# A change to a kernel

A Trainium2 kernel in Tile for eight cores. Each change is traced through the code before it is run; then its result is given, and at the end why.

## The inputs

From the reference program:

~~~python
kernel_name = 'mk_adaln_d1_jaxref_r4_d3448b'
~~~

The reference program's inputs, by name, type and shape, before any split over the cores:

~~~text
L0_attn_x: bfloat16 [2, 4096, 256]
L0_attn_f_in_proj: bfloat16 [1024, 256]
L0_attn_f_conv_w: bfloat16 [512, 1, 4]
L0_attn_f_conv_b: bfloat16 [512]
L0_attn_f_x_proj: bfloat16 [96, 512]
L0_attn_f_dt_w: bfloat16 [512, 64]
L0_attn_f_dt_b: bfloat16 [512]
L0_attn_f_A_log: bfloat16 [512, 16]
L0_attn_f_D: bfloat16 [512]
L0_attn_f_out_proj: bfloat16 [256, 512]
L0_attn_b_in_proj: bfloat16 [1024, 256]
L0_attn_b_conv_w: bfloat16 [512, 1, 4]
L0_attn_b_conv_b: bfloat16 [512]
L0_attn_b_x_proj: bfloat16 [96, 512]
L0_attn_b_dt_w: bfloat16 [512, 64]
L0_attn_b_dt_b: bfloat16 [512]
L0_attn_b_A_log: bfloat16 [512, 16]
L0_attn_b_D: bfloat16 [512]
L0_attn_b_out_proj: bfloat16 [256, 512]
L0_attn_ln_g: bfloat16 [256]
L0_attn_ln_b: bfloat16 [256]
L0_ffn_w1_w: bfloat16 [1024, 256]
L0_ffn_w1_s: bfloat16 [1024]
L0_ffn_w2_w: bfloat16 [1024, 256]
L0_ffn_w2_s: bfloat16 [1024]
L0_ffn_h1_w: bfloat16 [1024, 1024]
L0_ffn_h1_s: bfloat16 [1024]
L0_ffn_h2_w: bfloat16 [1024, 1024]
L0_ffn_h2_s: bfloat16 [1024]
L0_ffn_w3_w: bfloat16 [256, 1024]
L0_ffn_w3_s: bfloat16 [256]
L0_c: bfloat16 [2, 256]
L0_wmod: bfloat16 [256, 1536]
~~~

## The kernel

This version passes the check below.

~~~python
from concourse import mybir
import concourse.bass as bass
from concourse.kernels.custom_comms.mesh import tile_mesh_allgather_device, tile_mesh_alltoall_device
F = mybir.dt.float32
BF = mybir.dt.bfloat16
ACT = mybir.ActivationFunctionType
ALU = mybir.AluOpType
ALLC = ("core_a", "core_b", "hbm")
GROUPS = [list(range(8))]
EPS = 1e-5
NCH = 8
T = 512
def input_shard_spec():
    s = {
        "L0_attn_x": ("core_a", None, None),
        "L0_c": ("core_a", None),
        "L0_ffn_w3_w": (None, ALLC),
    }
    for n in ("w1", "w2", "h1", "h2"):
        s[f"L0_ffn_{n}_w"] = (ALLC, None)
        s[f"L0_ffn_{n}_s"] = (ALLC,)
    return s
def kernel(tc, ins, outs):
    nc = tc.nc
    V, S, G, SP = nc.vector, nc.scalar, nc.gpsimd, nc.sync
    class Counted:
        cols = 0.0
        def matmul(self, out, lhsT, rhs, **k):
            n = 1
            for d in rhs.shape[1:]:
                n *= d
            self.cols += n * rhs.shape[0] / 128
            return nc.tensor.matmul(out, lhsT, rhs, **k)
    PE = Counted()
    ins = {k: v[(slice(None),) * len(v.shape)] for k, v in ins.items()}
    out = outs[0]
    x_in = ins["L0_attn_x"][0].rearrange("(n p) m -> n p m", p=128)
    pid_sp = SP.partition_id()
    dir_sp = (pid_sp // 2) % 2
    half_sp = pid_sp % 2
    k_sp = pid_sp % 4
    pid_v = V.partition_id()
    dir_v = (pid_v // 2) % 2
    pid_a = S.partition_id()
    dir_a = (pid_a // 2) % 2
    base_a = (pid_a // 4) * 4
    from contextlib import ExitStack
    es = ExitStack()
    with es:
        pool = lambda name, bufs, **k: es.enter_context(tc.tile_pool(name=name, bufs=bufs, **k))
        cst = pool("cst", 1)
        dram = pool("dram", 1, space=bass.MemoryType.DRAM)
        dramr = pool("dramr", 2, space=bass.MemoryType.DRAM)
        w1 = pool("w1", 1)
        w2 = pool("w2", 2)
        w3 = pool("w3", 3)
        w4 = pool("w4", 4)
        wa = pool("wa", 4)
        psd = pool("psd", 2, space=bass.MemoryType.PSUM)
        psy = pool("psy", 1, space=bass.MemoryType.PSUM)
        psg = pool("psg", 3, space=bass.MemoryType.PSUM)
        def gbank(name="pg"):
            return psg.tile([128, 512], F, name=name, tag="pg")
        xin = {}
        def load_x(c):
            xt = w2.tile([128, 4, 256], BF, name="xt")
            for k in range(4):
                ti = 4 * c + k
                SP.dma_start(out=xt[:, k, :], in_=x_in[bass.ds(dir_sp * (31 - 2 * ti) + ti, 1)].rearrange("n p m -> (n p) m"))
            xin[c] = xt
        cT = cst.tile([128, 2], BF, name="cT")
        wmod = cst.tile([128, 2, 1536], BF, name="wmod")
        stg = cst.tile([128, 8, 22 * 128], BF, name="stg", tag="wall")
        sf = stg[:].rearrange("p a b -> p (a b)")
        s_ip = sf[:, 0:4096].rearrange("p (k m) -> p k m", m=256)
        s_op = sf[:, 4096:6144].rearrange("p (d h b c) -> p d h b c", d=2, h=2, b=2)
        s_xp = sf[:, 6144:7168].rearrange("p (k c) -> p k c", c=128)
        s_dw = sf[:, 7168:7680].rearrange("p (k r) -> p k r", r=64)
        s_al = sf[:, 7680:7808].rearrange("p (k r) -> p k r", r=16)
        s_cw = sf[:, 7808:7840].rearrange("p (k r) -> p k r", r=4)
        s_cb = sf[:, 7840:7848].rearrange("p (k r) -> p k r", r=1)
        s_db = sf[:, 7848:7856].rearrange("p (k r) -> p k r", r=1)
        s_D = sf[:, 7856:7864].rearrange("p (k r) -> p k r", r=1)
        W = lambda n, i: ins[f"L0_attn_{'fb'[i]}_{n}"]
        SP.dma_start(out=cT[:], in_=ins["L0_c"].rearrange("o (b p) -> p (o b)", p=128))
        for i in range(2):
            S.dma_start(out=s_ip[:, 8 * i:8 * i + 4, :], in_=W("in_proj", i)[0:512, :].rearrange("(h p) m -> p h m", p=128))
        wmod_in = ins["L0_wmod"].rearrange("(b p) e -> p b e", p=128)
        SP.dma_start(out=wmod[:, :, 0:512], in_=wmod_in[:, :, 0:512])
        for i in range(2):
            S.dma_start(out=s_cw[:, 4 * i:4 * i + 4, :], in_=W("conv_w", i).rearrange("(h p) o k -> p h (o k)", p=128))
        load_x(0)
        for i in range(2):
            SP.dma_start(out=s_al[:, 4 * i:4 * i + 4, :], in_=W("A_log", i).rearrange("(h p) r -> p h r", p=128))
        for i in range(2):
            S.dma_start(out=s_xp[0:96, 4 * i:4 * i + 4, :], in_=W("x_proj", i).rearrange("r (h c) -> r h c", c=128))
            SP.dma_start(out=s_ip[:, 8 * i + 4:8 * i + 8, :], in_=W("in_proj", i)[512:1024, :].rearrange("(h p) m -> p h m", p=128))
        for i in range(2):
            S.dma_start(out=s_cb[:, 4 * i:4 * i + 4, :], in_=W("conv_b", i).rearrange("(h p o) -> p h o", p=128, o=1))
            SP.dma_start(out=s_dw[:, 4 * i:4 * i + 4, :], in_=W("dt_w", i).rearrange("(h p) r -> p h r", p=128))
        for i in range(2):
            S.dma_start(out=s_db[:, 4 * i:4 * i + 4, :], in_=W("dt_b", i).rearrange("(h p o) -> p h o", p=128, o=1))
            SP.dma_start(out=s_D[:, 4 * i:4 * i + 4, :], in_=W("D", i).rearrange("(h p o) -> p h o", p=128, o=1))
        load_x(1)
        SP.dma_start(out=wmod[:, :, 512:1536], in_=wmod_in[:, :, 512:1536])
        for i in range(2):
            for b in range(2):
                SP.dma_start(out=s_op[:, i, :, b, :], in_=W("out_proj", i)[128 * b:128 * b + 128, :].rearrange("p (h c) -> p h c", c=256))
        M = mybir.EngineType
        es.enter_context(tc.manual_schedule(engines={M.Activation, M.PE, M.DVE, M.Pool}))
        I = cst.tile([128, 128], BF, name="I")
        IJ = cst.tile([128, 2, 128], BF, name="IJ")
        P = cst.tile([128, 128], BF, name="P")
        mask = cst.tile([128, 32], BF, name="mask")
        G.memset(IJ[:], 1.0)
        G.affine_select(out=IJ[:, 0, :], in_=IJ[:, 0, :], compare_op=ALU.is_equal, fill=0.0, base=0, pattern=[[-1, 128]], channel_multiplier=1)
        G.affine_select(out=IJ[:, 1, :], in_=IJ[:, 1, :], compare_op=ALU.is_equal, fill=0.0, base=-127, pattern=[[1, 128]], channel_multiplier=1)
        halo = cst.tile([128, 2, 3], BF, name="halo")
        G.memset(halo[:], 0.0)
        send = cst.tile([128, 8, 256], BF, name="send")
        V.memset(send[:], 0.0)
        hl = cst.tile([128, 2, 16], F, name="hl")
        V.memset(hl[:], 0.0)
        V.tensor_copy(I[:], IJ[:, 0, :])
        V.tensor_copy(P[:], IJ[:, bass.ds(dir_v, 1), :].rearrange("p a b -> p (a b)"))
        J = IJ[:, 1, :]
        V.tensor_reduce(out=mask[:], in_=IJ[:, 0, :].rearrange("p (q j) -> p j q", q=4), op=ALU.max, axis=mybir.AxisListType.X)
        wd = psd.tile([128, T, 2], F, name="pd")
        def warm_up(n):
            for _ in range(n):
                nc.tensor.matmul(wd[:, 0:256, :], I[:], send[:, 0:2, :], start=True, stop=True, skip_group_check=True)
        warm_up(15)
        half_v = pid_v % 2
        ipx = w3.tile([128, 4, 256], BF, name="ipx", tag="h")
        ipz = w3.tile([128, 2, 256], BF, name="ipz", tag="hc")
        xp = w3.tile([96, 4, 128], BF, name="xp", tag="hc")
        dw = cst.tile([128, 2, 64], BF, name="dw")
        al = cst.tile([128, 2, 16], BF, name="al")
        opw = w3.tile([128, 512], BF, name="opw", tag="hc")
        o4 = dir_v * 4 + half_v * 2
        r4 = dir_v * 4 + 2 - half_v * 2
        o8 = dir_v * 8 + half_v * 2
        r8 = dir_v * 8 + 2 - half_v * 2
        own4 = bass.ds(o4, 2)
        oth4 = bass.ds(r4, 2)
        nh = cst.tile([128, 4], F, name="nh")
        G.memset(nh[:], -0.5)
        xns = {}
        def rstd(var_ap, n, eps, name):
            ve = w2.tile([128, 4], F, name="ve_" + name)
            V.tensor_scalar_add(ve[:, 0:n], var_ap, eps)
            rs = w2.tile([128, 4], F, name="rs_" + name)
            G.tensor_tensor(rs[:, 0:n], ve[:, 0:n], nh[:, 0:n], ALU.pow)
            return rs
        def norm(c):
            xt = xin.pop(c)
            st = w2.tile([128, 4, 6], F, name="st")
            mv = w2.tile([128, 4, 2], F, name="mv")
            for k in range(4):
                V.bn_stats(st[:, k, :], xt[:, k, :])
                if k == 1:
                    yield
            for k in range(4):
                V.bn_aggr(mv[:, k, :], st[:, k, :])
            rs = rstd(mv[:, :, 1], 4, EPS, "p")
            yield
            nm = w2.tile([128, 4], F, name="nm")
            if c >= 2:
                V.scalar_tensor_tensor(nm[:], mv[:, :, 0], -1.0, rs[:], ALU.mult, ALU.mult)
            xn = xns[c] = w1.tile([128, 4, 256], BF, name="xn")
            for k in range(4):
                if c < 2:
                    V.tensor_scalar(xn[:, k, :], xt[:, k, :], mv[:, k, 0:1], rs[:, k:k + 1], ALU.subtract, ALU.mult)
                else:
                    S.activation(xn[:, k, :], xt[:, k, :], ACT.Identity, bias=nm[:, k:k + 1], scale=rs[:, k:k + 1])
            if c + 2 < NCH:
                load_x(c + 2)
            yield
        n0 = norm(0)
        next(n0)
        cwf = cst.tile([128, 16], F, name="cwf")
        cw3 = cwf[:].rearrange("p (k r) -> p k r", r=4)
        V.tensor_copy(cw3[:, 0:2], s_cw[:, own4, :])
        V.tensor_copy(cw3[:, 2:4], s_cw[:, oth4, :])
        next(n0)
        V.tensor_copy(ipx[:, 0:2], s_ip[:, bass.ds(o8, 2), :])
        V.tensor_copy(ipx[:, 2:4], s_ip[:, bass.ds(r8, 2), :])
        dg = wa.tile([128, 16, 128], BF, name="dg", tag="a")
        for tap in range(4):
            for g in range(4):
                i = 4 * g + tap
                (V if tap < 3 else G).tensor_scalar_mul(dg[:, i, :], I[:], cwf[:, i:i + 1])
        Wt = cst.tile([128, 4, 2, 512], BF, name="Wt")
        def fold_conv(tap):
            for mb in range(2):
                pw = gbank()
                warm_up(1)
                for g in range(4):
                    PE.matmul(pw[:, g * 128:(g + 1) * 128], ipx[:, g, mb * 128:(mb + 1) * 128], dg[:, g * 4 + tap, :], start=True, stop=True)
                if mb == 0:
                    V.tensor_copy(Wt[:, tap, mb, :], pw[:])
                else:
                    S.copy(Wt[:, tap, mb, :], pw[:])
        csf = cst.tile([128, 2], F, name="csf")
        S.activation(csf[:], cT[:], ACT.Silu)
        V.tensor_copy(al[:], s_al[:, own4, :])
        Aneg = cst.tile([128, 32], F, name="Aneg")
        S.activation(Aneg[:], al[:].rearrange("p a b -> p (a b)"), ACT.Exp)
        fold_conv(0)
        csp = cst.tile([128, 3, 2], BF, name="csp")
        r1 = cst.tile([128, 2], F, name="r1")
        r2 = cst.tile([128, 2], F, name="r2")
        V.tensor_copy(csp[:, 0], csf[:])
        V.tensor_sub(r1[:], csf[:], csp[:, 0])
        V.tensor_copy(csp[:, 1], r1[:])
        V.tensor_sub(r2[:], r1[:], csp[:, 1])
        V.tensor_copy(csp[:, 2], r2[:])
        modp = cst.tile([128, 4, 2], F, name="modp")
        def mods(i0):
            pm = gbank()
            for i in (i0, i0 + 1):
                v = (1, 0, 4, 3)[i]
                for mb in range(2):
                    n = 0
                    for part in range(3):
                        for kb in range(2):
                            PE.matmul(pm[:, i * 2 + mb:i * 2 + mb + 1], wmod[:, kb, v * 256 + mb * 128:v * 256 + mb * 128 + 128], csp[:, part, kb:kb + 1], start=(n == 0), stop=(n == 5))
                            n += 1
            V.tensor_copy(modp[:, i0:i0 + 2, :].rearrange("p a b -> p (a b)"), pm[:, 2 * i0:2 * i0 + 4])
            V.tensor_scalar_add(modp[:, i0:i0 + 1, :], modp[:, i0:i0 + 1, :], 1.0)
        fold_conv(1)
        mods(0)
        next(n0)
        CA, SA, CB, SB = (lambda mb, i=i: modp[:, i, mb:mb + 1] for i in range(4))
        cbf = cst.tile([128, 4], F, name="cbf")
        V.tensor_copy(cbf[:, 0:2].unsqueeze(2), s_cb[:, own4, :])
        V.tensor_copy(cbf[:, 2:4].unsqueeze(2), s_cb[:, oth4, :])
        fold_conv(2)
        fold_conv(3)
        dbDf = cst.tile([128, 2, 2], F, name="dbDf")
        Wz = cst.tile([128, 2, 256], BF, name="Wz")
        xpA = cst.tile([128, 4, 96], BF, name="xpA")
        dwT = cst.tile([64, 2, 128], BF, name="dwT")
        opT = cst.tile([128, 2, 256], BF, name="opT")
        dD = cst.tile([128, 2, 128], BF, name="dD")
        def prep_rest():
            V.tensor_copy(xp[:, 0:2], s_xp[0:96, own4, :])
            V.tensor_copy(xp[:, 2:4], s_xp[0:96, oth4, :])
            V.tensor_copy(ipz[:], s_ip[:, bass.ds(o8 + 4, 2), :])
            V.tensor_copy(dw[:], s_dw[:, own4, :])
            V.tensor_copy(dbDf[:, 0, :].unsqueeze(2), s_db[:, own4, :])
            V.tensor_copy(dbDf[:, 1, :].unsqueeze(2), s_D[:, own4, :])
            V.tensor_copy(opw[:].unsqueeze(1), s_op.rearrange("p d h b c -> p (d h) (b c)")[:, bass.ds(dir_v * 2 + half_v, 1), :])
            pw = gbank()
            for mb in range(2):
                for g in range(2):
                    PE.matmul(pw[:, mb * 256 + g * 128:mb * 256 + (g + 1) * 128], ipz[:, g, mb * 128:(mb + 1) * 128], I[:], start=True, stop=True)
            V.tensor_copy(Wz[:].rearrange("p a b -> p (a b)"), pw[:])
            pw = gbank()
            pw4 = pw[:, 0:384].rearrange("p (g c) -> p g c", g=4)
            for g in range(4):
                PE.matmul(pw4[:, g, :], xp[:, g, :], I[0:96, 0:96], start=True, stop=True)
            V.tensor_copy(xpA[:], pw4)
            pw = gbank()
            for g in range(2):
                PE.matmul(pw[0:64, g * 128:(g + 1) * 128], dw[:, g, :], I[:], start=True, stop=True)
            V.tensor_copy(dwT[:].rearrange("p a b -> p (a b)"), pw[0:64, 0:256])
            V.tensor_scalar_mul(Aneg[:], Aneg[:], -1.0)
            yield
            pw = gbank()
            for g in range(2):
                for mb in range(2):
                    PE.matmul(pw[:, g * 256 + mb * 128:g * 256 + (mb + 1) * 128], opw[:, mb * 256 + g * 128:mb * 256 + (g + 1) * 128], I[:], start=True, stop=True)
            V.tensor_copy(opT[:].rearrange("p a b -> p (a b)"), pw[:])
            for g in range(2):
                V.tensor_scalar_mul(dD[:, g, :], I[:], dbDf[:, 1, g:g + 1])
            yield
        wown = cst.tile([128, 22 * 128], BF, name="wown", tag="ev")
        wall = cst.tile([128, 8, 22 * 128], BF, name="wall")
        modb = cst.tile([128, 4, 256], F, name="modb")
        def prep_ffn():
            wn = {}
            dall = w1.tile([128, 4, 128], BF, name="dall", tag="t2")
            for n, cols in (("w1", 256), ("w2", 256), ("h1", 1024), ("h2", 1024)):
                t = (w3 if cols == 1024 else w1).tile([128, cols], BF, name=f"nat_{n}", tag={"w1": "xn2_0", "w2": "xn2_1"}.get(n, "hA"))
                SP.dma_start(out=t[:], in_=ins[f"L0_ffn_{n}_w"])
                s1 = cst.tile([128, 1], BF, name=f"s_{n}")
                SP.dma_start(out=s1[:], in_=ins[f"L0_ffn_{n}_s"].rearrange("(p o) -> p o", o=1))
                s1f = cst.tile([128, 1], F, name=f"sf_{n}")
                V.tensor_copy(s1f[:], s1[:])
                d = dall[:, len(wn), :]
                V.tensor_scalar_mul(d, I[:], s1f[:])
                wn[n] = (t, d)
            t3 = w2.tile([128, 2, 128], BF, name="nat_w3", tag="dd")
            SP.dma_start(out=t3[:], in_=ins["L0_ffn_w3_w"].rearrange("(b p) k -> p b k", p=128))
            s3 = cst.tile([128, 2], BF, name="s_w3")
            SP.dma_start(out=s3[:], in_=ins["L0_ffn_w3_s"].rearrange("(b p) -> p b", p=128))
            s3f = cst.tile([128, 2], F, name="sf_w3")
            V.tensor_copy(s3f[:], s3[:])
            d3 = w1.tile([128, 2, 128], BF, name="d_w3", tag="d2")
            for b in range(2):
                V.tensor_scalar_mul(d3[:, b, :], I[:], s3f[:, b:b + 1])
            blocks = []
            for n, nb in (("w1", 2), ("w2", 2), ("h1", 8), ("h2", 8)):
                t, d = wn[n]
                blocks += [(t[:, k * 128:(k + 1) * 128], d) for k in range(nb)]
            blocks += [(t3[:, b, :], d3[:, b, :]) for b in range(2)]
            yield
            for i0 in range(0, 22, 4):
                bl = blocks[i0:i0 + 4]
                pw = gbank()
                for i, (l, r) in enumerate(bl):
                    PE.matmul(pw[:, i * 128:(i + 1) * 128], l, r, start=True, stop=True)
                yield
                S.copy(wown[:, i0 * 128:(i0 + len(bl)) * 128], pw[:, 0:len(bl) * 128])
            mods(2)
            yield
            tile_mesh_allgather_device(tc, wall[:], wown[:], "R P F -> S P R F", replica_groups=GROUPS, stream="w")
            yield
            csb = cst.tile([128, 3, 2, 128], BF, name="csb", tag="recv4")
            V.tensor_copy(csb[:], csp[:].unsqueeze(3).broadcast_to([128, 3, 2, 128]))
            lnt = w2.tile([128, 2, 256], BF, name="lnt", tag="th")
            for i, n in enumerate(("ln_g", "ln_b")):
                SP.dma_start(out=lnt[:, i, :], in_=ins[f"L0_attn_{n}"].rearrange("(o m) -> o m", o=1).broadcast_to([128, 256]))
            def bc(v):
                pw = gbank()
                n = 0
                for part in range(3):
                    for kb in range(2):
                        PE.matmul(pw[:, 0:256], csb[:, part, kb, :], wmod[:, kb, v * 256:(v + 1) * 256], start=(n == 0), stop=(n == 5))
                        n += 1
                return pw
            def gate(pw, dst):
                sg = w1.tile([128, 256], F, name="sg", tag="t2")
                ab = w2.tile([128, 256], F, name="ab", tag="x1_0")
                V.tensor_scalar(sg[:], pw[:, 0:256], 0.0, 2.0, ALU.is_ge, ALU.mult)
                V.tensor_scalar_add(sg[:], sg[:], -1.0)
                V.tensor_mul(ab[:], sg[:], pw[:, 0:256])
                V.scalar_tensor_tensor(dst, ab[:], 0.25, sg[:], ALU.max, ALU.mult)
            ga = w1.tile([128, 256], F, name="ga", tag="d2")
            pw = bc(2)
            yield
            gate(pw, ga[:])
            pw = bc(5)
            yield
            gate(pw, modb[:, 3, :])
            yield
            V.tensor_mul(modb[:, 0, :], ga[:], lnt[:, 0, :])
            pw = bc(1)
            yield
            V.scalar_tensor_tensor(modb[:, 1, :], pw[:, 0:256], 1.0, ga[:], ALU.add, ALU.mult)
            pw = bc(0)
            yield
            V.tensor_add(modb[:, 2, :], pw[:, 0:256], lnt[:, 1, :])
            V.tensor_mul(modb[:, 2, :], modb[:, 2, :], ga[:])
            yield
            for r in range(8):
                G.tensor_mul(wall[:, r, 20 * 128:22 * 128], wall[:, r, 20 * 128:22 * 128], modb[:, 3, :])
                yield
        ch = {}
        def prologue(c):
            d = ch[c] = {}
            xn = xns.pop(c)
            hT = w1.tile([128, 2, 3 + T], BF, name="hT", tag="hT")
            S.copy(hT[:, :, 0:3], halo[:])
            pts = []
            for mb in range(2):
                pt = gbank()
                pts.append(pt)
                for k in range(4):
                    PE.matmul(pt[:, k * 128:(k + 1) * 128], xn[:, k, mb * 128:(mb + 1) * 128], P[:], start=True, stop=True)
            yield
            for mb in range(2):
                S.activation(hT[:, mb, 3:], pts[mb][:], ACT.Identity, bias=SA(mb), scale=CA(mb))
            xz = w2.tile([128, 6, T], BF, name="xz")
            xi, zs = d["xi"], d["zs"] = xz[:, 0:4, :], xz[:, 4:6, :]
            for g in range(4):
                pt = gbank()
                for tap in range(4):
                    for mb in range(2):
                        PE.matmul(pt[:], Wt[:, tap, mb, g * 128:(g + 1) * 128], hT[:, mb, tap:tap + T], start=(tap == 0 and mb == 0), stop=(tap == 3 and mb == 1), skip_group_check=True)
                    if tap == 1:
                        yield
                if g == 0:
                    S.copy(halo[:], hT[:, :, T:T + 3])
                yield
                S.activation(xz[:, g, :], pt[:], ACT.Silu if c == 0 else ACT.Identity, bias=cbf[:, g:g + 1])
            pts = []
            for g in range(2):
                pt = gbank()
                pts.append(pt)
                for mb in range(2):
                    PE.matmul(pt[:], Wz[:, mb, g * 128:(g + 1) * 128], hT[:, mb, 3:3 + T], start=(mb == 0), stop=(mb == 1))
            yield
            if c == 0:
                for g in range(2):
                    S.activation(xz[:, 4 + g, :], pts[g][:], ACT.Silu)
            else:
                for g in range(2):
                    S.copy(xz[:, 4 + g, :], pts[g][:])
                xzf = xz[:].rearrange("p a b -> p (a b)")
                S.activation(xzf, xzf, ACT.Silu)
            yield
            pt = gbank()
            for g in range(4):
                PE.matmul(pt[0:96, :], xpA[:, g, :], xi[:, g, :], start=(g == 0), stop=(g == 3))
            yield
            dcs = w1.tile([96, T], BF, name="dcs")
            (V.tensor_copy if c == 0 else S.copy)(dcs[:], pt[0:96, :])
            dc = d["dc"] = dramr.tile([16, T], BF, name="dcd")
            SP.dma_start(out=dc[:], in_=dcs[80:96, :])
            pts = []
            for g in range(2):
                pt = gbank()
                pts.append(pt)
                PE.matmul(pt[:], dwT[:, g, :], dcs[0:64, :], start=True, stop=True)
            yield
            dt = d["dt"] = w2.tile([128, 2, T], BF, name="dt")
            for g in range(2):
                S.activation(dt[:, g, :], pts[g][:], ACT.Softplus, bias=dbDf[:, 0, g:g + 1])
            pt2 = gbank()
            pb = pt2[:, 0:128].rearrange("p (b s) -> p b s", s=16)
            for b in range(8):
                for par in range(2):
                    PE.matmul(pb[64 * par:64 * par + 64, b, :], dcs[64:80, b::8], I[64:80, 64:80], start=True, stop=True)
            yield
            BT = w2.tile([128, 8, 8], BF, name="BT")
            pv = pt2[:, 0:128].rearrange("p (b pp r s) -> p b pp r s", b=8, pp=4, r=2)
            for par in range(2):
                (V.tensor_copy if c == 0 else S.copy)(BT[64 * par:64 * par + 64].rearrange("p b (pp s) -> p b pp s", pp=4), pv[64 * par:64 * par + 64, :, :, par, :])
            dgB = d["dgB"] = w2.tile([128, 8, 32, 8], BF, name="dgB")
            half_dgB = lambda E, b0: E.tensor_mul(dgB[:, b0:b0 + 4], mask[:].unsqueeze(1).unsqueeze(3).broadcast_to([128, 4, 32, 8]), BT[:, b0:b0 + 4].unsqueeze(2).broadcast_to([128, 4, 32, 8]))
            half_dgB(G, 0)
            u = w1.tile([128, 2, T], BF, name="u", tag="hT")
            for g in range(2):
                V.tensor_mul(u[:, g, :], dt[:, g, :], xi[:, g, :])
            uT = d["uT"] = w2.tile([128, 2, 8, 128], BF, name="uT")
            for g in range(2):
                pts = []
                for b0 in range(0, 8, 4):
                    pt = gbank()
                    pts.append(pt)
                    for b in range(4):
                        for par in range(2):
                            PE.matmul(pt[64 * par:64 * par + 64, b * 128:(b + 1) * 128], u[:, g, b0 + b::8], I[:], start=True, stop=True)
                if g == 0:
                    half_dgB(V if c == 0 else G, 4)
                yield
                for i, b0 in enumerate((0, 4)):
                    E = V.tensor_copy if c == 0 and g == 0 else S.copy
                    E(uT[:, g, b0:b0 + 4, :].rearrange("p a b -> p (a b)"), pts[i][:])
            yield
        recv = {}
        NP = 16 * NCH
        A_, PD_, H_, HC_, CQ_, YAC_ = {}, {}, {}, {}, {}, {}
        def idx(n):
            return n // 16, n % 8, (n // 8) % 2
        def e_cq(n):
            c, p, g = idx(n)
            t = CQ_[n] = w4.tile([128, 2, T], BF, name="Cq")
            SP.dma_start(out=t[:], in_=ch[c]["dc"][2 * p:2 * p + 2, :].unsqueeze(0).broadcast_to([128, 2, T]))
        def e_exp(n):
            c, p, g = idx(n)
            a = A_[n] = wa.tile([128, 2, T], F, name="a")
            for s in range(2):
                i = g * 16 + 2 * p + s
                S.activation(a[:, s, :], ch[c]["dt"][:, g, :], ACT.Exp, scale=Aneg[:, i:i + 1])
        def e_pd(n, warm=0):
            c, p, g = idx(n)
            par, pp = p % 2, p // 2
            uT, dgB = ch[c]["uT"], ch[c]["dgB"]
            pd = PD_[n] = psd.tile([128, T, 2], F, name="pd")
            for _ in range(warm):
                PE.matmul(pd[:, 0:256, :], I[:], Wt[:, 0, 0, :], start=True, stop=True, skip_group_check=True)
            for b in range(8):
                for q in range(2):
                    r = 64 * par + 32 * q
                    PE.matmul(pd[:, q * 256 + b:(q + 1) * 256:8, :], uT[r:r + 32, g, b, :], dgB[r:r + 32, b, :, 2 * pp:2 * pp + 2], start=True, stop=True, skip_group_check=True)
        def e_scan(n):
            c, p, g = idx(n)
            h = H_[n] = w3.tile([128, 2, T], BF, name="h")
            a, pd = A_.pop(n), PD_.pop(n)
            for s in range(2):
                V.tensor_tensor_scan(h[:, s, :], a[:, s, :], pd[:, :, s], hl[:, g, 2 * p + s:2 * p + s + 1], ALU.mult, ALU.add)
        def e_hc(n):
            c, p, g = idx(n)
            h = H_.pop(n)
            hc = HC_[n] = w3.tile([128, 2, T], BF, name="hc")
            G.tensor_mul(hc[:], h[:], CQ_.pop(n)[:])
            if c + 1 < NCH:
                G.tensor_copy(hl[:, g, 2 * p:2 * p + 2], h[:, :, T - 1])
        def e_yac(n):
            c, p, g = idx(n)
            if p == 0:
                YAC_[c, g] = psy.tile([128, T], F, name="yac")
                PE.matmul(YAC_[c, g][:], dD[:, g, :], ch[c]["xi"][:, g, :], start=True, stop=False, skip_group_check=True)
            hc = HC_.pop(n)
            for s in range(2):
                PE.matmul(YAC_[c, g][:], I[:], hc[:, s, :], start=False, stop=(p == 7 and s == 1), skip_group_check=True)
        def post(c):
            zs = ch[c]["zs"]
            yg = w1.tile([128, 2, T], BF, name="yg")
            for g in range(2):
                V.tensor_mul(yg[:, g, :], YAC_[c, g][:], zs[:, g, :])
                yield
            snd = send
            for k in range(0, 4, 2):
                po = gbank()
                for kk in range(2):
                    for g in range(2):
                        PE.matmul(po[:, kk * 256:(kk + 1) * 256], yg[:, g, (k + kk) * 128:(k + kk + 1) * 128], opT[:, g, :], start=(g == 0), stop=(g == 1))
                yield
                for kk in range(2):
                    slot = base_a + (k + kk) + dir_a * (3 - 2 * (k + kk))
                    S.copy(snd[:, bass.ds(slot, 1), :].rearrange("p a b -> p (a b)"), po[:, kk * 256:(kk + 1) * 256])
            yield
            rv = recv[c] = cst.tile([128, 8, 256], BF, name=f"recv{c}", tag=f"recv{c if c < 5 else 8 - c}")
            tile_mesh_alltoall_device(tc, rv[:], snd[:], replica_groups=GROUPS)
            yield
        def ffn(c):
            js = (c, NCH - 1 - c)
            x1s, xn2s, pfs, xos, ths = [], [], [], [], []
            mixd = {}
            def mixX(ji):
                xo = xos[ji]
                st = w1.tile([128, 6], F, name="st2")
                mv = w2.tile([128, 2], F, name="mv2")
                V.bn_stats(st[:], xo[:])
                V.bn_aggr(mv[:], st[:])
                rs = rstd(mv[:, 1:2], 1, EPS, "x")
                t3 = w1.tile([128, 256], F, name="t3", tag="t2")
                t2 = w2.tile([128, 256], F, name="t2", tag="t2")
                G.tensor_add(t3[:], xo[:], modb[:, 2, :])
                G.tensor_scalar(t2[:], xo[:], mv[:, 0:1], rs[:, 0:1], ALU.subtract, ALU.mult)
                G.tensor_mul(t2[:], t2[:], modb[:, 1, :])
                G.tensor_add(t2[:], t2[:], t3[:])
                mixd[ji] = t2
            def mixA(ji):
                th = ths[ji]
                st = w1.tile([128, 6], F, name="st4")
                mv = w2.tile([128, 2], F, name="mv4")
                dd = w2.tile([128, 256], BF, name="dd")
                V.tensor_add(dd[:], th[:, 0:256], th[:, 256:512])
                V.bn_stats(st[:], dd[:])
                V.bn_aggr(mv[:], st[:])
                mixd[ji] = (dd, mv, rstd(mv[:, 1:2], 1, 16 * EPS, "d"), mixd[ji])
            def mixB(ji):
                dd, mv, rs, t2 = mixd[ji]
                d2 = w1.tile([128, 256], F, name="d2")
                V.scalar_tensor_tensor(d2[:], dd[:], mv[:, 0:1], modb[:, 0, :], ALU.subtract, ALU.mult)
                x1 = w2.tile([128, 256], F, name="x1", tag=f"x1_{ji}")
                V.scalar_tensor_tensor(x1[:], d2[:], rs[:, 0:1], t2[:], ALU.mult, ALU.add)
                x1s.append(x1)
                st3 = w2.tile([128, 6], F, name="st3")
                mv3 = w2.tile([128, 2], F, name="mv3")
                V.bn_stats(st3[:], x1[:])
                V.bn_aggr(mv3[:], st3[:])
                mixd[ji] = (mv3, rstd(mv3[:, 1:2], 1, EPS, "f"))
            def mixC(ji):
                mv3, rs3 = mixd[ji]
                xn2 = w1.tile([128, 256], BF, name="xn2", tag=f"xn2_{ji}")
                V.tensor_scalar(xn2[:], x1s[ji][:], mv3[:, 0:1], rs3[:, 0:1], ALU.subtract, ALU.mult)
                xn2s.append(xn2)
            for ji, j in enumerate(js):
                xo = w2.tile([128, 256], BF, name="xo")
                xos.append(xo)
                SP.dma_start(out=xo[:], in_=x_in[bass.ds(k_sp + 4 * j, 1)].rearrange("n p m -> (n p) m"))
            yield
            for ji in range(2):
                mixX(ji)
                yield
            for ji, j in enumerate(js):
                pf = gbank()
                pfs.append(pf)
                rf, rb = recv[j], recv[NCH - 1 - j]
                for hh, (r_, M, sl) in enumerate(((rf, I[:], (0, 1, 4, 5)), (rb, J, (2, 3, 6, 7)))):
                    for n, s_ in enumerate(sl):
                        PE.matmul(pf[:, hh * 256:(hh + 1) * 256], M, r_[:, s_, :], start=(n == 0), stop=(n == 3))
                if ji == 0:
                    yield
            for ji in range(2):
                th = w2.tile([128, 512], BF, name="th")
                ths.append(th)
                S.activation(th[:], pfs[ji][:], ACT.Tanh, scale=0.5)
                if ji == 0:
                    yield
            mixA(0)
            yield
            mixA(1)
            yield
            mixB(0)
            yield
            mixB(1)
            yield
            mixC(0)
            mixC(1)
            pt = gbank()
            for mb in range(2):
                for ji in range(2):
                    PE.matmul(pt[:, mb * 256 + ji * 128:mb * 256 + (ji + 1) * 128], xn2s[ji][:, mb * 128:(mb + 1) * 128], I[:], start=True, stop=True)
            yield
            h2 = w1.tile([128, 2, 256], BF, name="h2")
            for mb in range(2):
                V.tensor_scalar(h2[:, mb, :], pt[:, mb * 256:(mb + 1) * 256], CB(mb), SB(mb), ALU.mult, ALU.add)
            yield
            flat = lambda t, o: t[:, o:o + 2, :].rearrange("p a b -> p (a b)")
            hA = w3.tile([128, 8, 256], BF, name="hA", tag="hA")
            def l1(o, base):
                pt = gbank()
                for oo in range(2):
                    for k in range(2):
                        PE.matmul(pt[:, oo * 256:(oo + 1) * 256], wall[:, o + oo, (base + k) * 128:(base + k + 1) * 128], h2[:, k, :], start=(k == 0), stop=(k == 1))
                return pt
            if tail:
                for o in range(0, 8, 2):
                    pa, pb = l1(o, 0), l1(o, 2)
                    S.activation(flat(hA, o), pa[:], ACT.Silu)
                    V.tensor_mul(flat(hA, o), flat(hA, o), pb[:])
                    yield
            else:
                for o in range(0, 8, 4):
                    pts = [l1(o, 0), l1(o + 2, 0)]
                    yield
                    for i in range(2):
                        S.copy(flat(hA, o + 2 * i), pts[i][:])
                hAf = hA[:].rearrange("p a b -> p (a b)")
                S.activation(hAf, hAf, ACT.Silu)
                for o in range(0, 8, 4):
                    pts = [l1(o, 2), l1(o + 2, 2)]
                    yield
                    for i in range(2):
                        V.tensor_mul(flat(hA, o + 2 * i), flat(hA, o + 2 * i), pts[i][:])
                yield
            for base in (4, 12):
                hB = w3.tile([128, 8, 256], BF, name="hB", tag="hA")
                for o in range(0, 8, 2):
                    pt = gbank()
                    for oo in range(2):
                        if oo and not tail:
                            yield
                        for k in range(8):
                            PE.matmul(pt[:, oo * 256:(oo + 1) * 256], wall[:, o + oo, (base + k) * 128:(base + k + 1) * 128], hA[:, k, :], start=(k == 0), stop=(k == 7), skip_group_check=True)
                    if tail:
                        S.activation(flat(hB, o), pt[:], ACT.Gelu)
                        yield
                    else:
                        yield
                        S.copy(flat(hB, o), pt[:])
                if not tail:
                    hBf = hB[:].rearrange("p a b -> p (a b)")
                    S.activation(hBf, hBf, ACT.Gelu)
                    yield
                hA = hB
            y = w1.tile([128, 2, 256], BF, name="y")
            pt = gbank()
            for ji in range(2):
                if ji and not tail:
                    yield
                for k in range(8):
                    PE.matmul(pt[:, ji * 256:(ji + 1) * 256], hA[:, k, ji * 128:(ji + 1) * 128], wall[:, k, 20 * 128:22 * 128], start=(k == 0), stop=(k == 7), skip_group_check=True)
            yield
            for ji in range(2):
                V.tensor_add(y[:, ji, :], pt[:, ji * 256:(ji + 1) * 256], x1s[ji][:])
            yield
            ev = cst.tile([128, 8, 512], BF, name="ev", tag="ev")
            tile_mesh_allgather_device(tc, ev[:], y[:].rearrange("p a b -> p (a b)"), "R P F -> S P R F", replica_groups=GROUPS, stream="y")
            yield
            for b in range(2):
                for ji, j in enumerate(js):
                    SP.dma_start(out=out[b, 512 * j:512 * (j + 1), :].rearrange("(k p) m -> p k m", p=128), in_=ev[:, 4 * b:4 * b + 4, ji * 256:(ji + 1) * 256])
            yield
        def run(g):
            for _ in g:
                pass
        NORM = [-7, -5, -3]
        PRO = [-1, 0, 1, 2, 3, 4, 5, 6, 7, 8, 9, 10, 11, 12, 13, 14, 15]
        POST = [-6.5, 1.5, 2, 3, 4, 5]
        FFN = [1, 3, 6, 7, 8, 9, 10, 11, 12, 13, 13.5, 14, 15, 16, 17.5, 18.5, 20, 21, 22, 23, 24, 25, 26, 27, 28, 30, 31, 32, 33, 33, 34, 35, 35, 36, 38, 39, 40.5, 41, 47]
        FFN6 = [1, 3, 6, 7, 8, 9, 10, 11, 12, 13, 13.5, 14, 15, 16, 17.5, 18.5, 20, 20, 21, 21, 22, 23, 23, 24, 25, 27, 27, 28, 28, 29, 29, 30, 30, 31, 32, 32, 32, 32, 40]
        FFN7 = [1, 3, 6, 7, 8, 9, 10, 11, 12, 13, 13.5]
        PREP = [3, 5, 6, 8, 10, 13, 14, 15, 24, 26, 27, 28, 30, 31, 32, 35] + [64 + x for x in (1, 2, 3, 4, 5, 6, 7, 8, 9)]
        sched = {}
        tail = []
        def plan(g, base, slots):
            for x in slots:
                sched.setdefault(base + x, []).append(g)
        p0 = prologue(0)
        next(p0)
        pr = prep_rest()
        next(pr)
        warm_up(2)
        next(p0)
        next(p0)
        next(pr)
        run(norm(1))
        for _ in range(13):
            next(p0)
        plan(p0, 1, [0])
        for c in range(NCH):
            base = 16 * c
            if c > 0:
                plan(post(c - 1), base, POST)
            if c + 1 < NCH:
                plan(prologue(c + 1), base, PRO if c else [0] + PRO[1:])
            if c + 2 < NCH:
                plan(norm(c + 2), base + 16, NORM)
            if c >= 5:
                f6 = ffn(c - 1)
                plan(f6, base, FFN if c < 6 else FFN6 if c < 7 else FFN7)
        plan(prep_ffn(), 0, PREP)
        fin = post(NCH - 1)
        plan(fin, NP, POST[:1])
        f7 = ffn(NCH - 1)
        plan(f7, NP, [-5])
        for n in range(3):
            e_cq(n)
        e_exp(0)
        e_exp(1)
        e_exp(2)
        e_pd(0)
        for i in range(NP):
            for g_ in sched.pop(i - 0.5, []):
                next(g_, None)
            warm = max(0, min(2, round((2150 - PE.cols) / 512))) if i else 0
            if i + 1 < NP:
                e_pd(i + 1, warm)
            PE.cols = 0.0
            if i >= 2:
                e_yac(i - 2)
            e_scan(i)
            e_hc(i)
            if i + 3 < NP:
                e_cq(i + 3)
            for g_ in sched.pop(i, []):
                next(g_, None)
            if i + 3 < NP:
                e_exp(i + 3)
        e_yac(NP - 2)
        e_yac(NP - 1)
        def adv(g_, k):
            for _ in range(k):
                next(g_, None)
        run(fin)
        tail.append(True)
        rest = [g_ for k in sorted(sched) for g_ in sched[k] if g_ is not fin and g_ is not f6]
        for g_ in rest[:-1]:
            next(g_, None)
        adv(f7, 2)
        adv(f6, 4 + 2)
        adv(rest[-1], 1)
        adv(f7, 6)
        adv(f6, 2 + 4)
        adv(f7, 2)
        adv(f6, 3)
        run(f7)
        run(f6)
~~~

## The check

Each version is built for the chip and then run in the instruction-level simulator with its race detector on. The run must end, and the outputs must be finite and agree with the reference within bounds. A version can fail by a data race, a semaphore race, a deadlock, NaN or inf, wrong values, a read of memory that it has not written, or a refusal by the build. The simulator fills memory that was never written with NaN and refuses most reads of bytes that still belong to an earlier tile. Tile gives a tile its slot at its first write; tiles of one tag take their slots in the order in which the code first writes them, while other ready work may be reordered; a deadlock over slots is found when the kernel is built. The race detector takes semaphore waits and drains, with what follows from them, as order. Queue order serves between TensorE's matmuls and transposes, except in the row-tile case below; on another engine it does not order a compute instruction's write after an earlier compute instruction's read, whatever the distance. It also counts as data races, when nothing orders them, two engines on one PSUM bank and 32-partition quadrant, reads included; two matmuls from different row tiles of one tiling mode into one bank and quadrant; and two Pool instructions in which different Q7 cores both read or both write the same 16 partitions, the cores being counted from each operand's start partition. A wait on an engine's compute instruction covers its earlier compute instructions. Most reads of SBUF or PSUM bytes last written under another tensor's name are refused, padding included.

## Change 1, to the kernel above

~~~diff
--- before.py
+++ after.py
@@ -183,13 +183,13 @@
         V.tensor_copy(cw3[:, 0:2], s_cw[:, own4, :])
         V.tensor_copy(cw3[:, 2:4], s_cw[:, oth4, :])
         next(n0)
-        V.tensor_copy(ipx[:, 0:2], s_ip[:, bass.ds(o8, 2), :])
-        V.tensor_copy(ipx[:, 2:4], s_ip[:, bass.ds(r8, 2), :])
         dg = wa.tile([128, 16, 128], BF, name="dg", tag="a")
         for tap in range(4):
             for g in range(4):
                 i = 4 * g + tap
                 (V if tap < 3 else G).tensor_scalar_mul(dg[:, i, :], I[:], cwf[:, i:i + 1])
+        V.tensor_copy(ipx[:, 0:2], s_ip[:, bass.ds(o8, 2), :])
+        V.tensor_copy(ipx[:, 2:4], s_ip[:, bass.ds(r8, 2), :])
         Wt = cst.tile([128, 4, 2, 512], BF, name="Wt")
         def fold_conv(tap):
             for mb in range(2):
@@ -471,7 +471,7 @@
             uT, dgB = ch[c]["uT"], ch[c]["dgB"]
             pd = PD_[n] = psd.tile([128, T, 2], F, name="pd")
             for _ in range(warm):
-                PE.matmul(pd[:, 0:256, :], I[:], Wt[:, 0, 0, :], start=True, stop=True, skip_group_check=True)
+                PE.matmul(pd[:, 0:256, :], I[:], wmod[:, 0, 0:512], start=True, stop=True, skip_group_check=True)
             for b in range(8):
                 for q in range(2):
                     r = 64 * par + 32 * q
@@ -520,46 +520,62 @@
         def ffn(c):
             js = (c, NCH - 1 - c)
             x1s, xn2s, pfs, xos, ths = [], [], [], [], []
-            mixd = {}
+            mixd, mixs, dds = {}, {}, {}
             def mixX(ji):
-                xo = xos[ji]
-                st = w1.tile([128, 6], F, name="st2")
-                mv = w2.tile([128, 2], F, name="mv2")
-                V.bn_stats(st[:], xo[:])
-                V.bn_aggr(mv[:], st[:])
-                rs = rstd(mv[:, 1:2], 1, EPS, "x")
+                if ji == 0:
+                    st = w2.tile([128, 2, 6], F, name="st2")
+                    mv = w2.tile([128, 2, 2], F, name="mv2")
+                    nm = w2.tile([128, 2], F, name="nm2")
+                    for b in range(2):
+                        V.bn_stats(st[:, b, :], xos[b][:])
+                    for b in range(2):
+                        V.bn_aggr(mv[:, b, :], st[:, b, :])
+                    rs = rstd(mv[:, :, 1], 2, EPS, "x")
+                    V.scalar_tensor_tensor(nm[:], mv[:, :, 0], -1.0, rs[:, 0:2], ALU.mult, ALU.mult)
+                    for b in range(2):
+                        mixd[b] = w2.tile([128, 256], F, name="t2", tag="t2")
+                        S.activation(mixd[b][:], xos[b][:], ACT.Identity, bias=nm[:, b:b + 1], scale=rs[:, b:b + 1])
+                t2 = mixd[ji]
                 t3 = w1.tile([128, 256], F, name="t3", tag="t2")
-                t2 = w2.tile([128, 256], F, name="t2", tag="t2")
-                G.tensor_add(t3[:], xo[:], modb[:, 2, :])
-                G.tensor_scalar(t2[:], xo[:], mv[:, 0:1], rs[:, 0:1], ALU.subtract, ALU.mult)
+                G.tensor_add(t3[:], xos[ji][:], modb[:, 2, :])
                 G.tensor_mul(t2[:], t2[:], modb[:, 1, :])
                 G.tensor_add(t2[:], t2[:], t3[:])
-                mixd[ji] = t2
             def mixA(ji):
                 th = ths[ji]
+                if ji == 0:
+                    mixs["mv"] = w2.tile([128, 2, 2], F, name="mv4")
+                mv = mixs["mv"]
                 st = w1.tile([128, 6], F, name="st4")
-                mv = w2.tile([128, 2], F, name="mv4")
-                dd = w2.tile([128, 256], BF, name="dd")
+                dd = dds[ji] = w2.tile([128, 256], BF, name="dd")
                 V.tensor_add(dd[:], th[:, 0:256], th[:, 256:512])
                 V.bn_stats(st[:], dd[:])
-                V.bn_aggr(mv[:], st[:])
-                mixd[ji] = (dd, mv, rstd(mv[:, 1:2], 1, 16 * EPS, "d"), mixd[ji])
+                V.bn_aggr(mv[:, ji, :], st[:])
+                if ji == 1:
+                    mixs["rs"] = rstd(mv[:, :, 1], 2, 16 * EPS, "d")
             def mixB(ji):
-                dd, mv, rs, t2 = mixd[ji]
+                t2, mv, rs = mixd[ji], mixs["mv"], mixs["rs"]
                 d2 = w1.tile([128, 256], F, name="d2")
-                V.scalar_tensor_tensor(d2[:], dd[:], mv[:, 0:1], modb[:, 0, :], ALU.subtract, ALU.mult)
-                x1 = w2.tile([128, 256], F, name="x1", tag=f"x1_{ji}")
-                V.scalar_tensor_tensor(x1[:], d2[:], rs[:, 0:1], t2[:], ALU.mult, ALU.add)
+                V.scalar_tensor_tensor(d2[:], dds[ji][:], mv[:, ji, 0:1], modb[:, 0, :], ALU.subtract, ALU.mult)
+                if c == 6:
+                    if ji == 0:
+                        mixs["x1"] = w1.tile([128, 2, 256], F, name="x1", tag="hT")
+                    x1 = mixs["x1"][:, ji, :]
+                else:
+                    x1 = w2.tile([128, 256], F, name="x1", tag=f"x1_{ji}")[:]
+                V.scalar_tensor_tensor(x1, d2[:], rs[:, ji:ji + 1], t2[:], ALU.mult, ALU.add)
                 x1s.append(x1)
+                if ji == 0:
+                    mixs["mv3"] = w2.tile([128, 2, 2], F, name="mv3")
+                mv3 = mixs["mv3"]
                 st3 = w2.tile([128, 6], F, name="st3")
-                mv3 = w2.tile([128, 2], F, name="mv3")
-                V.bn_stats(st3[:], x1[:])
-                V.bn_aggr(mv3[:], st3[:])
-                mixd[ji] = (mv3, rstd(mv3[:, 1:2], 1, EPS, "f"))
+                V.bn_stats(st3[:], x1)
+                V.bn_aggr(mv3[:, ji, :], st3[:])
+                if ji == 1:
+                    mixs["rs3"] = rstd(mv3[:, :, 1], 2, EPS, "f")
             def mixC(ji):
-                mv3, rs3 = mixd[ji]
+                mv3, rs3 = mixs["mv3"], mixs["rs3"]
                 xn2 = w1.tile([128, 256], BF, name="xn2", tag=f"xn2_{ji}")
-                V.tensor_scalar(xn2[:], x1s[ji][:], mv3[:, 0:1], rs3[:, 0:1], ALU.subtract, ALU.mult)
+                V.tensor_scalar(xn2[:], x1s[ji], mv3[:, ji, 0:1], rs3[:, ji:ji + 1], ALU.subtract, ALU.mult)
                 xn2s.append(xn2)
             for ji, j in enumerate(js):
                 xo = w2.tile([128, 256], BF, name="xo")
@@ -576,14 +592,10 @@
                 for hh, (r_, M, sl) in enumerate(((rf, I[:], (0, 1, 4, 5)), (rb, J, (2, 3, 6, 7)))):
                     for n, s_ in enumerate(sl):
                         PE.matmul(pf[:, hh * 256:(hh + 1) * 256], M, r_[:, s_, :], start=(n == 0), stop=(n == 3))
-                if ji == 0:
-                    yield
-            for ji in range(2):
+                yield
                 th = w2.tile([128, 512], BF, name="th")
                 ths.append(th)
                 S.activation(th[:], pfs[ji][:], ACT.Tanh, scale=0.5)
-                if ji == 0:
-                    yield
             mixA(0)
             yield
             mixA(1)
@@ -604,7 +616,7 @@
                 V.tensor_scalar(h2[:, mb, :], pt[:, mb * 256:(mb + 1) * 256], CB(mb), SB(mb), ALU.mult, ALU.add)
             yield
             flat = lambda t, o: t[:, o:o + 2, :].rearrange("p a b -> p (a b)")
-            hA = w3.tile([128, 8, 256], BF, name="hA", tag="hA")
+            hA = (cst if c == 5 else w3).tile([128, 8, 256], BF, name="hA", tag="Wt" if c == 5 else "hA")
             def l1(o, base):
                 pt = gbank()
                 for oo in range(2):
@@ -618,18 +630,16 @@
                     V.tensor_mul(flat(hA, o), flat(hA, o), pb[:])
                     yield
             else:
-                for o in range(0, 8, 4):
-                    pts = [l1(o, 0), l1(o + 2, 0)]
+                for o in range(0, 8, 2):
+                    pt = l1(o, 0)
                     yield
-                    for i in range(2):
-                        S.copy(flat(hA, o + 2 * i), pts[i][:])
+                    S.copy(flat(hA, o), pt[:])
                 hAf = hA[:].rearrange("p a b -> p (a b)")
                 S.activation(hAf, hAf, ACT.Silu)
-                for o in range(0, 8, 4):
-                    pts = [l1(o, 2), l1(o + 2, 2)]
+                for o in range(0, 8, 2):
+                    pt = l1(o, 2)
                     yield
-                    for i in range(2):
-                        V.tensor_mul(flat(hA, o + 2 * i), flat(hA, o + 2 * i), pts[i][:])
+                    V.tensor_mul(flat(hA, o), flat(hA, o), pt[:])
                 yield
             for base in (4, 12):
                 hB = w3.tile([128, 8, 256], BF, name="hB", tag="hA")
@@ -660,7 +670,7 @@
                     PE.matmul(pt[:, ji * 256:(ji + 1) * 256], hA[:, k, ji * 128:(ji + 1) * 128], wall[:, k, 20 * 128:22 * 128], start=(k == 0), stop=(k == 7), skip_group_check=True)
             yield
             for ji in range(2):
-                V.tensor_add(y[:, ji, :], pt[:, ji * 256:(ji + 1) * 256], x1s[ji][:])
+                V.tensor_add(y[:, ji, :], pt[:, ji * 256:(ji + 1) * 256], x1s[ji])
             yield
             ev = cst.tile([128, 8, 512], BF, name="ev", tag="ev")
             tile_mesh_allgather_device(tc, ev[:], y[:].rearrange("p a b -> p (a b)"), "R P F -> S P R F", replica_groups=GROUPS, stream="y")
@@ -675,8 +685,8 @@
         NORM = [-7, -5, -3]
         PRO = [-1, 0, 1, 2, 3, 4, 5, 6, 7, 8, 9, 10, 11, 12, 13, 14, 15]
         POST = [-6.5, 1.5, 2, 3, 4, 5]
-        FFN = [1, 3, 6, 7, 8, 9, 10, 11, 12, 13, 13.5, 14, 15, 16, 17.5, 18.5, 20, 21, 22, 23, 24, 25, 26, 27, 28, 30, 31, 32, 33, 33, 34, 35, 35, 36, 38, 39, 40.5, 41, 47]
-        FFN6 = [1, 3, 6, 7, 8, 9, 10, 11, 12, 13, 13.5, 14, 15, 16, 17.5, 18.5, 20, 20, 21, 21, 22, 23, 23, 24, 25, 27, 27, 28, 28, 29, 29, 30, 30, 31, 32, 32, 32, 32, 40]
+        FFN = [1, 3, 6, 7, 8, 9, 10, 11, 12, 13, 13.5, 21, 22, 23, 24, 25, 26.5, 27.5, 28.5, 29.5, 30, 31, 32, 32, 33, 33, 34, 34, 35, 36, 36, 37, 37, 38, 38, 39, 40, 41, 42, 43, 44.5, 45, 47]
+        FFN6 = [1, 3, 6, 7, 8, 9, 10, 11, 12, 13, 13.5, 14, 15, 15, 16, 16, 17.5, 18.5, 19.5, 20, 20, 21, 21, 22, 22, 23, 23, 24, 25, 26, 27, 27, 28, 28, 29, 30, 30, 31, 32, 32, 32, 32, 40]
         FFN7 = [1, 3, 6, 7, 8, 9, 10, 11, 12, 13, 13.5]
         PREP = [3, 5, 6, 8, 10, 13, 14, 15, 24, 26, 27, 28, 30, 31, 32, 35] + [64 + x for x in (1, 2, 3, 4, 5, 6, 7, 8, 9)]
         sched = {}
~~~

### Trace

1. Hunks in order.
- Prologue: the two `ipx` copies move below the `dg` loop (w3 tag `h`, wa tag `a`).
- `e_pd`: the warm matmul reads `wmod[:, 0, 0:512]` instead of `Wt[:, 0, 0, :]`.
- mixX, mixA, mixB, mixC: statistics are batched over both ji; `st2` goes w1 to w2 as [128,2,6], `nm2` is new, `mv2`/`mv4`/`mv3` become [128,2,2], t2 comes from ScalarE, and for c == 6 x1 is one tile under w1 tag `hT`.
- pf/tanh loop: each tanh now precedes the next `gbank()`.
- `hA`: for c == 5 it comes from cst, tag `Wt`.
- First ffn layer: one bank per yield instead of two.
- y add: `x1s[ji]` without `[:]`.
- FFN and FFN6 slot lists.

2. `ipx`: who reads it before the moved copies? Only `fold_conv`, first called after `Aneg`. The `dg` loop reads `I` and `cwf` only. Both writes still precede the reader.

3. Warm operand. `wmod[:, 0, 0:512]` is [128,512] bf16, the shape of the old operand. It is filled by the `wmod[:, :, 0:512]` DMA and never rewritten. The output in `pd` is overwritten by the later `start=True` matmuls, and both are TensorE writes. `PE.cols` counts the same 512.

4. Does anything read `Wt` after hA(5) takes its slot? With `e_pd` changed, the remaining reader is the prologue's conv. prologue(7) runs at 96 + PRO; conv ends on its 9th call, slot 7, so 103. ffn(5) is planned at c=6, base 96, with FFN6. Its first hA write is the `S.copy` of call 13. FFN6 entries 12, 13, 14 are 14, 15, 15, so that is 111. The slot holds 8192 B and hA needs 4096 B. All eight column blocks are written by the four copies before `hAf` is read.

5. Yield counts. New ffn, not tail: calls 1-11 as before, 12-15 first layer, 16-19 second branch, 20 ends it, 21-29 base 4, 30-38 base 12, 39-43 y. FFN has 11+5+4+9+9+5 = 43 entries, FFN6 the same. FFN6 slots 32,32,32,32,40 fall at 128 and beyond, so five entries reach `rest`, and 38 calls run before. In the tail the y loop loses its inner yield, so calls 39-42 do matmul, add, gather and store, and the fifth ends the generator. FFN's last is 80+47 = 127, inside the loop; 44.5 pops at i=125. The call counts of f6 and f7 (FFN7, `adv`) are untouched, since the pf/tanh section still has two yields.

6. Is the one-buffer `h2` overwritten early? h2(4) is written at 93.5; its last reader, call 19, is at 80+28.5 = 108.5. h2(5) is written at 96+13.5 = 109.5. h2(5)'s last reader is at 96+19.5 = 115.5, and h2(6) is written at 125.5. Each writer comes after the last reader in the code.

7. w3 tag `hA`, three slots. hA(4) is written at 102 and read to call 28, 114. hB(4)a: 112 to 120. hB(4)b: 117 to 123. hB(5)a: call 23 at 117, read to call 37 at 126. hB(5)b: call 32 at 123, into the tail. At 117 hA(4) is done, so three are live. At 123 hB(4)a is done, and ffn(4)'s call 40 runs before ffn(5)'s call 32, because it was planned first. Never four.

8. x1. w2 tags `x1_0` and `x1_1` have two slots: x1(4) lives to call 41 (124.5), x1(5) to the tail, x1(7) is written after 124.5. x1(6) sits in `hT`: first write call 8, 112+11 = 123. The last `hT` owner is u(7), read by uT matmuls at 109 and 110, and no later prologue exists. It needs 2048 B where hT needs 2060 B. Each half is written by its mixB before `bn_stats`, mixC and the y add read it. Those consumers all lost `[:]` together.

9. PSUM tag `pg`, three slots: can a writer wait on a reader that waits on it? Around 96 the prologue holds one bank during conv, two after call 10 (slot 8). At 104 the order is ffn(4), prologue(7), ffn(5). ffn(4)'s l1 and pf0 are live, and Wz asks for two, so a fourth is asked for. The next reader is `S.activation(th[:], ...)` on pf0, whose matmuls precede the blocked write; ScalarE has nothing before it that needs the blocked matmul. pf1 then waits for the `S.copy` of ffn(4)'s l1 at 105. Ahead of that copy on ScalarE stands `e_exp(107)`, whose slot was freed by scan 103. No cycle.

10. The same question at 105: l1(0,2) waits for the prologue's Wz copies, which follow Silu on ScalarE and need only earlier matmuls. At 109 ffn(5)'s transposes are a fourth request; ffn(4)'s call 20 `V.tensor_mul` at 109.5 reads a bank filled at 108.5 and frees it. At 110 ffn(5)'s l1 waits for the uT copies at 111, filled before it on TensorE; `e_exp(113)` in front needs dt(7), produced at 108. From 112 on ffn(4) and ffn(5) hold one each, post(6) one at 114-116, ffn(6) one from 119: three at most.

11. mix chain. `mixX(0)` reads both `xos`, appended before it. `nm2` is written for two columns and read for two. `rstd(..., 2, ...)` writes columns 0:2 and those are read. Identity with [128,1] bias and scale gives x*rs - mean*rs, which the Trainium skill's ScalarE page allows as pointer operands; input bf16, output fp32 in SBUF. `mixs["rs"]` is set in mixA(1), before mixB(0); `rs3` in mixB(1), before mixC(0). t2 of ffn(5) at 99 follows ffn(4)'s mixB at 92, so two slots suffice.

12. Collectives. alltoall(6) at 117, allgather y(4) at 80+45 = 125, then alltoall(7) and y(5) in the tail: the order among them is as before. The helpers' bodies are left out. recv(5) reuses tag recv3 at 101, after ffn(4)'s reads at 87 and 88. `ev` and `y` of ffn(5) come in the tail, after 127.

13. Space, in bytes per partition padded to 32. cst 102464; w1 12384-32 = 12352; w2 48448+128+64 = 48640; w3 24576; w4 8192; wa 16384. Total 212608. The Trainium skill's SBUF page gives about 208 KiB usable, about 212,800, so about 200 remain. Whatever the unseen helpers take in SBUF is not printed, and their calls do not change.

14. Weighing. No certain fault was met. The riskiest new access is hA(5) in the `Wt` slot; the `e_pd` line now reading `wmod` closes it, with prologue(7) finishing conv at 103 against a write at 111. Next is the bank pressure at 104-111, where each blocked write waits only on readers of earlier matmuls. What is left is the thin space margin and the unseen helpers. The forecast is a pass.

Verdict before the run: it passes the check (chance of passing: 85 in 100).

### Result

The version passed the check.

## Why change 1 passed

A near version deadlocked:

~~~text
concourse.bass_interp.DeadlockException: Deadlock detected!
Tile hB_6077 (needed by I-6144, InstTensorCopy from kernel.py::653) is waiting for a slot of tag 'hA' of pool 'w3' (bufs=3); all of that tag's slots are held by hA_5729, hB_5699, hB_6058.
Tile pg_6191 (needed by I-6192, InstMatmult from kernel.py::33) is waiting for a slot of tag 'pg' (without tag= or offset=, a tile's tag is its name) of pool 'psg' (bufs=3); all of that tag's slots are held by pg_6078, pg_6119, pg_6145.
[cut]
~~~

From that version to this one (the hunks that bear on the fault; 4 others are left out):

~~~diff
--- before.py
+++ after.py
@@ -472,5 +472,5 @@
             pd = PD_[n] = psd.tile([128, T, 2], F, name="pd")
             for _ in range(warm):
-                PE.matmul(pd[:, 0:256, :], I[:], Wt[:, 0, 0, :], start=True, stop=True, skip_group_check=True)
+                PE.matmul(pd[:, 0:256, :], I[:], wmod[:, 0, 0:512], start=True, stop=True, skip_group_check=True)
             for b in range(8):
                 for q in range(2):
@@ -612,5 +617,5 @@
             yield
             flat = lambda t, o: t[:, o:o + 2, :].rearrange("p a b -> p (a b)")
-            hA = w3.tile([128, 8, 256], BF, name="hA", tag="hA")
+            hA = (cst if c == 5 else w3).tile([128, 8, 256], BF, name="hA", tag="Wt" if c == 5 else "hA")
             def l1(o, base):
                 pt = gbank()
~~~

The easiest break was the three-slot `hA` tag of `w3` around slot 117. There ffn(4) is in its second `hB` while ffn(5) starts its first. At 117 the line `hB = w3.tile(..., tag="hA")` is first written for both. hA(4) was last read at 114, so hB(4)b can have its slot. hB(4)a is read until 120 and hB(4)b until 123. The line `hA = (cst if c == 5 else w3).tile(...)` keeps hA(5), read until 120, out of that tag, so hB(5)a finds the third slot.

In the near version hA(5) was in `w3`. The message has `hB_6077` waiting while `hA_5729`, `hB_5699` and `hB_6058` hold all three. By tile order these are likely hB(5)a waiting on hA(5), hB(4)a and hB(4)b. The blocked copy I-6144 likely holds one `pg` bank, and later ScalarE copies stand behind it. I-6192 then waits for a bank, so the matmuls that would free the three tiles cannot run.

Borrowing `Wt` is sound because `e_pd` now reads `wmod`, and prologue(7)'s last conv is issued at 103, before the write at 111. The deciding rule, a tag shares its `bufs` slots and a new tile waits for a release, comes from the code and the message.

On a chip. No chip run of this version is shown, and a pass in the simulator leaves that open.

The trace in hindsight. The forecast was right. Step 7 decided it: its lifetimes recount correctly (hA(4) to 114, hB(4)a 112 to 120, hB(4)b 117 to 123, hB(5)a from 117), and with hA(5) added they give the four claimants of the near message. Step 4 closes the borrowed slot at 103 against 111. The 212608 bytes of step 13 recount exactly.

Step 7 stops before the tail's hA(6) and hA(7). Step 12 and the end of step 13 rested on helper bodies left out. The pass settles the tail slots and the thin space margin, and the helper calls for the simulator only.

To carry over. When a schedule of interleaved generators is changed, list for each pool tag the first write and last read of every live tile in slot order and compare with `bufs`. If a tile is moved into a constant's tag to make room, check that every reader of that constant, warm-up matmuls included, ends before the new first write.
